# A change to a kernel

A Trainium2 kernel in Tile for eight cores. Each change is traced through the code before it is run; then its result is given, and at the end why.

## The inputs

From the reference program:

~~~python
kernel_name = 'mk_xattn_ffn_d2_seqx_r4_dc2b4e'
~~~

The reference program's inputs, by name, type and shape, before any split over the cores:

~~~text
x: bfloat16 [8, 256, 256]
ctx_1024: bfloat16 [8, 256, 256]
L0_xattn_Wq: bfloat16 [256, 256]
L0_xattn_bq: bfloat16 [256]
L0_xattn_Wk: bfloat16 [256, 256]
L0_xattn_bk: bfloat16 [256]
L0_xattn_Wv: bfloat16 [256, 256]
L0_xattn_bv: bfloat16 [256]
L0_xattn_Wo: bfloat16 [256, 256]
L0_xattn_bo: bfloat16 [256]
L0_ffn_router_weight: bfloat16 [8, 256]
L0_ffn_w1: bfloat16 [8, 512, 256]
L0_ffn_w2: bfloat16 [8, 256, 256]
L1_xattn_Wq: bfloat16 [256, 256]
L1_xattn_bq: bfloat16 [256]
L1_xattn_Wk: bfloat16 [256, 256]
L1_xattn_bk: bfloat16 [256]
L1_xattn_Wv: bfloat16 [256, 256]
L1_xattn_bv: bfloat16 [256]
L1_ffn_router_w: bfloat16 [8, 256]
L1_ffn_actor_w1: bfloat16 [50, 256]
L1_ffn_actor_b1: bfloat16 [50]
L1_ffn_actor_w2: bfloat16 [6, 50]
L1_ffn_actor_b2: bfloat16 [6]
L1_ffn_gate_w: bfloat16 [8, 672, 256]
L1_ffn_up_w: bfloat16 [8, 672, 256]
L1_ffn_down_w: bfloat16 [8, 256, 672]
~~~

## The kernel

This version passes the check below.

~~~python
import concourse.bass as bass
from concourse import mybir
from concourse.masks import make_identity
BF = mybir.dt.bfloat16
H16 = mybir.dt.float16
F = mybir.dt.float32
A = mybir.ActivationFunctionType
AX = mybir.AxisListType
OP = mybir.AluOpType
EPS = 1e-5
RG = [list(range(8))]
def input_shard_spec():
    b = ("core_a", "core_b", "hbm")
    return {"x": (b, None, None), "ctx_1024": (b, None, None)}
def kernel(tc, ins, outs):
    nc = tc.nc
    from contextlib import ExitStack
    with ExitStack() as es:
        cst = es.enter_context(tc.sbuf_pool(name="cst", bufs=1))
        class Stream:
            pass
        S = []
        for t in range(2):
            st = Stream()
            st.t = t
            st.wk = es.enter_context(tc.sbuf_pool(name=f"wk{t}", bufs=1))
            st.wk4 = es.enter_context(tc.sbuf_pool(name=f"wq{t}", bufs=4))
            st.wk8 = es.enter_context(tc.sbuf_pool(name=f"wr{t}", bufs=7))
            st.lg = es.enter_context(tc.psum_pool(name=f"plg{t}", bufs=1))
            S.append(st)
        U = [es.enter_context(tc.psum_pool(name=f"pun{i}", bufs=1)) for i in range(4)]
        tr = es.enter_context(tc.psum_pool(name="ptr", bufs=1))
        pfl = es.enter_context(tc.psum_pool(name="pfl", bufs=1))
        es.enter_context(tc.manual_schedule())
        busy = [None, None]
        used = [0, 0, 0, 0, 0]
        def bank(pool, name, dt=F, own2=False):
            if isinstance(pool, int):
                own = [0, 1] if pool == 0 else [2, 3]
                if busy[1 - pool] is None and not own2:
                    own = [0, 1, 2, 3]
                i = min(own, key=lambda j: used[j])
                used[4] += 1
                used[i] = used[4]
                pool = U[i]
            return pool.tile([128, 512 if dt == F else 1024], dt, tag="b", name=name)
        def full(name):
            ap = ins[name]
            return ap[tuple(slice(None) for _ in ap.shape)]
        def fl2(ap):
            return ap.rearrange("p a b -> p (a b)")
        W = {}
        P0, P1 = "L0_xattn_", "L1_xattn_"
        def mkw(key, eng):
            W[key] = cst.tile([128, 3, 256], BF, name=key)
            eng.memset(W[key][:, 2, :], 0.0)
        def loadw(key, bias, eng, eng2):
            t = W[key]
            eng.dma_start(out=t[:, 0:2, :], in_=full(key).rearrange("(k p) n -> p k n", p=128))
            eng2.dma_start(out=t[0:1, 2, :], in_=full(bias).unsqueeze(0))
        ident1 = cst.tile([128, 1], H16, name="ident1")
        nc.gpsimd.memset(ident1[:], 1.0)
        zer = cst.tile([128, 128], H16, name="zer")
        nc.vector.memset(zer[:], 1.0)
        flb = [None]
        def fill(n, cols=128):
            if flb[0] == "off":
                return
            if flb[0] is None:
                flb[0] = bank(pfl, "flb")
            for _ in range(n):
                nc.tensor.matmul(flb[0][:, 0:cols], zer[:], zer[:, 0:cols], start=True, stop=True, skip_group_check=True)
        ident = cst.tile([128, 128], H16, name="ident")
        make_identity(nc, ident[:])
        xb = cst.tile([128, 2, 256], BF, name="xb")
        ctxT = cst.tile([128, 2, 256], BF, name="ctxT")
        nc.sync.dma_start_transpose(out=ctxT[:], in_=full("ctx_1024").rearrange("o s h -> (o s) h"))
        nc.scalar.dma_start(out=xb[:], in_=full("x").rearrange("o (t p) h -> p (o t) h", p=128))
        VA = {}
        for l in range(2):
            S[l].qb = cst.tile([128, 4, 4, 128], H16, name=f"qb{l}")
            nc.vector.memset(S[l].qb[:].rearrange("p a b c -> p (a b c)"), 0.0)
            VA[l] = cst.tile([128, 2, 16, 17], H16, name=f"VA{l}")
            nc.gpsimd.memset(VA[l][:, :, :, 16:17], 1.0)
        for k in ("Wk", "Wq", "Wv", "Wo"):
            mkw(P0 + k, nc.gpsimd)
        loadw(P0 + "Wk", P0 + "bk", nc.scalar, nc.gpsimd)
        loadw(P0 + "Wq", P0 + "bq", nc.scalar, nc.gpsimd)
        loadw(P0 + "Wv", P0 + "bv", nc.sync, nc.gpsimd)
        loadw(P0 + "Wo", P0 + "bo", nc.sync, nc.gpsimd)
        ones = cst.tile([128, 256], BF, name="ones")
        mhalf = cst.tile([128, 1], F, name="mhalf")
        nc.vector.memset(mhalf[:], -0.5)
        QW, KW, KT = {}, {}, {}
        for l in range(2):
            KW[l] = cst.tile([128, 3, 16, 32], BF, name=f"WkP{l}")
            QW[l] = cst.tile([128, 3, 16, 32], BF, name=f"WqP{l}")
        nc.vector.memset(KW[0][:], 0.0)
        nc.vector.memset(QW[0][:], 0.0)
        nc.vector.memset(ones[:], 1.0)
        w1T, w2T, gT, uT, dT = [], [], [], [], []
        w1f = full("L0_ffn_w1").rearrange("e i h -> (e i) h")
        w2f = full("L0_ffn_w2").rearrange("e h i -> (e h) i")
        gf = full("L1_ffn_gate_w").rearrange("e i h -> (e i) h")
        uf = full("L1_ffn_up_w").rearrange("e i h -> (e i) h")
        df = full("L1_ffn_down_w").rearrange("e h i -> (e h) i")
        def ldT(lst, name, shape, src):
            t = cst.tile(shape, BF, name=f"{name}{len(lst)}")
            nc.sync.dma_start_transpose(out=t[:], in_=src)
            lst.append(t)
        for c in range(4):
            ldT(w1T, "w1T", [128, 2, 1024], w1f[c * 1024:(c + 1) * 1024, :])
            if c % 2 == 0:
                ldT(w2T, "w2T", [128, 2, 1024], w2f[c * 512:c * 512 + 1024, :])
        for c in range(4):
            ldT(gT, "gT", [128, 2, 1344], gf[c * 1344:(c + 1) * 1344, :])
            ldT(uT, "uT", [128, 2, 1344], uf[c * 1344:(c + 1) * 1344, :])
            ldT(dT, "dT", [128, 5, 512], df[c * 512:(c + 1) * 512, 0:640])
        def prep_pads(l, eng, nm):
            dst = (KW if nm == "k" else QW)[l]
            eng.tensor_copy(dst[:, :, :, 0:16], W[f"L{l}_xattn_W{nm}"][:].rearrange("p k (h d) -> p k h d", d=16))
            eng.memset(dst[0:1, 2, :, 16:17], 4.0 if nm == "k" else (-3.0, -4.0)[l])
        def kv_k(l, pool, gp, dve=False):
            if gp == 0:
                KT[l] = cst.tile([128, 4, 256], H16, name=f"KT{l}")
            pt = bank(pool, "kps")
            for gi in range(2):
                g = gp * 2 + gi
                for k in range(3):
                    nc.tensor.matmul(pt[:, gi * 256:(gi + 1) * 256], fl2(KW[l][:, k, 4 * g:4 * g + 4, :]), ctxT[:, k, :] if k < 2 else ones[:], start=(k == 0), stop=(k == 2))
                    if gi * 3 + k < 5:
                        yield
            o = fl2(KT[l][:, 2 * gp:2 * gp + 2, :])
            if dve:
                nc.vector.tensor_scalar(out=o, in0=pt[:], scalar1=0.25, scalar2=None, op0=OP.mult)
            else:
                nc.scalar.activation(o, pt[:], A.Copy, scale=0.25)
            yield
        def kv_v(l, pool):
            va = VA[l]
            pt = bank(pool, "vps")
            for kb in range(2):
                for k in range(3):
                    nc.tensor.matmul(pt[:, kb * 256:(kb + 1) * 256], ctxT[:, k, kb * 128:(kb + 1) * 128] if k < 2 else ones[:, 0:128], W[f"L{l}_xattn_Wv"][:, k, :], start=(k == 0), stop=(k == 2))
                    if kb * 3 + k < 5:
                        yield
            nc.vector.tensor_copy(va[:, :, :, 0:16], pt[:].rearrange("p (k h d) -> p k h d", k=2, d=16))
            yield
        def kv1():
            flb[0] = "off"
            for gp in range(2):
                yield from kv_k(1, pfl, gp, True)
                for _ in range(3):
                    yield
            yield from kv_v(1, pfl)
            flb[0] = None
            yield
            prep_router()
            yield
        tab = ["exp"]
        tiny = cst.tile([128, 1], F, name="tiny")
        def table(name):
            if tab[0] != name:
                nc.scalar.activation(tiny[:], mhalf[:], A.Exp if name == "exp" else A.Silu)
                tab[0] = name
        def evac(o, i, dve):
            if dve:
                nc.vector.tensor_copy(o, i)
            else:
                nc.scalar.activation(o, i, A.Copy)
        rcs = cst.tile([128, 2, 2, 16], F, name="rcs")
        flag = cst.tile([1, 1], mybir.dt.int32, name="flag")
        def safe():
            ok = cst.tile([128, 2, 2, 16], F, name="ok")
            okl = cst.tile([128, 2, 2, 16], F, name="okl")
            for l, lo, hi in ((0, 0.005, 6e4), (1, 0.005, 6e4)):
                nc.vector.tensor_scalar(out=okl[:, l], in0=rcs[:, l], scalar1=1 / hi, scalar2=None, op0=OP.is_gt)
                nc.vector.scalar_tensor_tensor(out=ok[:, l], in0=rcs[:, l], scalar=1 / lo, in1=okl[:, l], op0=OP.is_lt, op1=OP.mult)
            yield
            om = cst.tile([128, 1], F, name="om")
            nc.vector.tensor_reduce(out=om[:], in_=ok[:].rearrange("p a b c -> p (a b c)"), axis=AX.X, op=OP.min)
            omh = cst.tile([128, 1], H16, name="omh")
            nc.vector.tensor_copy(omh[:], om[:])
            yield
            flb[0] = "off"
            fp = bank(pfl, "flagps")
            nc.tensor.matmul(fp[0:1, 0:1], omh[:], ident1[:], start=True, stop=True)
            yield
            nc.vector.tensor_scalar(out=flag[:], in0=fp[0:1, 0:1], scalar1=-1.0, scalar2=128.0, op0=OP.mult, op1=OP.add)
            yield
        def g_max(l, s):
            nm = s.wk.tile([128, 16, 32], H16, name="nm")
            nc.vector.memset(nm[:], 0.0)
            q1 = s.wk.tile([128, 512], F, name="q1")
            nc.vector.tensor_copy(q1[:], s.qps[:])
            for h in range(16):
                sb = bank(s.t, "smax")
                nc.tensor.matmul(sb[:, 0:256], s.qb[:, h % 4, h // 4, :], KT[l][:, h // 4, :], start=True, stop=True)
                nc.vector.tensor_reduce(out=nm[:, h, 16:17], in_=sb[:, 0:256], axis=AX.X, op=OP.max, negate=True)
                yield 0.6
            pt = bank(tr, "nmT", H16)
            for g in range(4):
                nc.tensor.transpose(pt[:, g * 128:(g + 1) * 128], fl2(nm[:, 4 * g:4 * g + 4, :]), ident[:])
            nc.vector.tensor_tensor(out=q1[:], in0=q1[:], in1=pt[:, 0:512], op=OP.add)
            spread(s, q1, True)
            yield 0.6
        trb = [False]
        def take():
            while trb[0]:
                yield 0.15
            trb[0] = True
        def g_ln(s, src, tag, dve=False, tb=None):
            wk = s.wk
            st = wk.tile([128, 6], F, name="st")
            mv = wk.tile([128, 2], F, name="mv")
            nc.vector.bn_stats(st[:], src)
            yield 0.45
            nc.vector.bn_aggr(mv[:], st[:])
            rstd = wk.tile([128, 1], F, name="rstd")
            nc.vector.tensor_scalar(out=mv[:, 1:2], in0=mv[:, 1:2], scalar1=EPS, scalar2=None, op0=OP.add)
            nc.gpsimd.tensor_tensor(out=rstd[:], in0=mv[:, 1:2], in1=mhalf[:], op=OP.pow)
            yield 1.15
            xn = wk.tile([128, 256], H16, name="xn")
            nc.vector.tensor_scalar(out=xn[:], in0=src, scalar1=mv[:, 0:1], scalar2=rstd[:], op0=OP.subtract, op1=OP.mult)
            yield 0.45
            if tb is None:
                yield from take()
            pt = bank(tb or tr, "xTps", H16)
            for k in range(2):
                nc.tensor.transpose(pt[:, k * 128:(k + 1) * 128], xn[:, k * 128:(k + 1) * 128], ident[:])
            yield 0.3
            s.hT = wk.tile([128, 2, 128], H16, name="hT" + tag)
            evac(fl2(s.hT[:]), pt[:, 0:256], dve)
            if tb is None:
                trb[0] = False
            yield 0.4
        def spread(s, ps, dve):
            for j in range(4):
                r = slice(32 * j, 32 * j + 32)
                evac(s.qb[r, j, :, :].rearrange("p g t -> p (g t)"), ps[r, 0:512], j % 2 == 0 if dve is None else dve)
        def g_q(l, s, dve=None):
            yield from take()
            qps = bank(tr, "qps")
            for g in range(4):
                for k in range(3):
                    nc.tensor.matmul(qps[:, g * 128:(g + 1) * 128], fl2(QW[l][:, k, 4 * g:4 * g + 4, :]), s.hT[:, k, :] if k < 2 else ones[:, 0:128], start=(k == 0), stop=(k == 2))
            s.qps = qps
            yield 0.9
            spread(s, qps, dve)
            trb[0] = False
            yield 1.3
        def g_attn(l, s, ahead, side=None, npc=3):
            ops = s.ops = bank(s.lg, "ops")
            sbs = {}
            def scores(b):
                g, kb = b // 2, b % 2
                sb = sbs[b] = bank(s.t, "st", own2=(l == 1))
                nc.tensor.matmul(sb[:].rearrange("p (j t) -> p j t", j=4), KT[l][:, g, kb * 128:(kb + 1) * 128], s.qb[:, :, g, :], start=True, stop=True)
            for b in range(ahead):
                scores(b)
            yield 0.4
            Es = {}
            def av(b):
                g, kb = b // 2, b % 2
                for j in range(4):
                    h = 4 * g + j
                    nc.tensor.matmul(ops[:, h * 17:h * 17 + 17], Es[b][:, j, :], VA[l][:, kb, h, :], start=(b == 0 and j == 0), stop=(kb == 1), skip_group_check=True)
            for b in range(8):
                Es[b] = s.wk4.tile([128, 4, 128], H16, name="E")
                nc.scalar.activation(fl2(Es[b][:]), sbs[b][:], A.Exp)
                if b:
                    av(b - 1)
                if b + ahead < 8:
                    scores(b + ahead)
                elif busy[1 - s.t] is None:
                    fill(4)
                if side is not None:
                    for _ in range(npc):
                        if next(side, "end") == "end":
                            fill(1)
                elif busy[1 - s.t] is None:
                    fill(2)
                yield 0.5
            for _ in side or ():
                pass
            if busy[1 - s.t] is None:
                fill(6)
            av(7)
            yield 0.3
        def g_norm(l, s, src, dve=False):
            wk = s.wk
            ov = s.ops[:, 0:272].rearrange("p (h d) -> p h d", d=17)
            rc = rcs[:, l, s.t, :]
            nc.vector.reciprocal(rc, ov[:, :, 16])
            yield 0.3
            rcb = rc.unsqueeze(2).to_broadcast([128, 16, 16])
            xo = wk.tile([128, 256], F, name=f"xo{l}")
            cx = wk.tile([128, 256], H16 if l == 0 else F, name=f"cx{l}")
            nc.vector.tensor_tensor(out=cx[:].rearrange("p (h d) -> p h d", d=16), in0=ov[:, :, 0:16], in1=rcb, op=OP.mult)
            if l == 0:
                yield 0.5
                yield from take()
                pt = bank(tr, "cTps", H16)
                for k in range(2):
                    nc.tensor.transpose(pt[:, k * 128:(k + 1) * 128], cx[:, k * 128:(k + 1) * 128], ident[:])
                yield 0.3
                cT = wk.tile([128, 2, 128], H16, name="cT")
                evac(fl2(cT[:]), pt[:, 0:256], dve)
                trb[0] = False
                yield 0.4
                yield from take()
                po = bank(tr, "wops")
                for k in range(3):
                    nc.tensor.matmul(po[:, 0:256], cT[:, k, :] if k < 2 else ones[:, 0:128], W["L0_xattn_Wo"][:, k, :], start=(k == 0), stop=(k == 2))
                yield 0.5
                nc.vector.tensor_tensor(out=xo[:], in0=po[:, 0:256], in1=src, op=OP.add)
                trb[0] = False
                yield 0.5
            else:
                nc.vector.tensor_tensor(out=xo[:], in0=cx[:], in1=src, op=OP.add)
                yield 0.8
            s.x = xo[:]
        rT, aT, dL = [], {}, []
        tri = cst.tile([128, 8, 8], F, name="tri")
        rwn = cst.tile([8, 2, 256], BF, name="rwn")
        aw1n = cst.tile([50, 256], BF, name="aw1n")
        aw2n = cst.tile([6, 50], BF, name="aw2n")
        dn = cst.tile([128, 2, 8, 32], BF, name="dn")
        identb = cst.tile([128, 128], BF, name="identb")
        b1z = cst.tile([128, 56], BF, name="b1z")
        def loads2():
            g = nc.gpsimd
            g.dma_start(out=rwn[:, 0, :], in_=full("L0_ffn_router_weight"))
            g.dma_start(out=rwn[:, 1, :], in_=full("L1_ffn_router_w"))
            g.dma_start(out=aw1n[:], in_=full("L1_ffn_actor_w1"))
            g.dma_start(out=aw2n[:], in_=full("L1_ffn_actor_w2"))
            for k in "kvq":
                mkw(P1 + "W" + k, g)
                loadw(P1 + "W" + k, P1 + "b" + k, g, g)
            g.memset(tri[:], 0.0)
            for e in range(1, 8):
                g.memset(tri[:, e, 0:e], 1.0)
            g.memset(KW[1][:], 0.0)
            prep_pads(1, g, "k")
            g.memset(QW[1][:], 0.0)
            g.memset(b1z[:], 0.0)
        def loads3():
            g = nc.gpsimd
            prep_pads(1, g, "q")
            for b in range(2):
                g.dma_start(out=dn[:, b], in_=df[:, 640:672].rearrange("(e b p) i -> b p e i", b=2, p=128)[b])
            g.dma_start(out=b1z[0:1, 0:50], in_=full("L1_ffn_actor_b1").unsqueeze(0))
            g.dma_start(out=b1z[0:1, 50:56], in_=full("L1_ffn_actor_b2").unsqueeze(0))
        def prep_router():
            pt = bank(pfl, "rwps", BF)
            for l in range(2):
                for k in range(2):
                    nc.tensor.transpose(pt[:, (2 * l + k) * 8:(2 * l + k) * 8 + 8], rwn[:, l, k * 128:(k + 1) * 128], identb[0:8, 0:8])
            for k in range(2):
                nc.tensor.transpose(pt[:, 64 + 64 * k:64 + 64 * k + 50], aw1n[:, k * 128:(k + 1) * 128], identb[0:50, 0:50])
            nc.tensor.transpose(pt[0:50, 256:262], aw2n[:], identb[0:6, 0:6])
            r = cst.tile([128, 4, 8], BF, name="rT")
            nc.vector.tensor_copy(fl2(r[:]), pt[:, 0:32])
            rT.append(r)
            a1 = cst.tile([128, 2, 50], BF, name="a1T")
            nc.vector.tensor_copy(a1[:], pt[:, 64:192].rearrange("p (k a) -> p k a", k=2)[:, :, 0:50])
            a2 = cst.tile([50, 6], BF, name="a2T")
            nc.vector.tensor_scalar(out=a2[:], in0=pt[0:50, 256:262], scalar1=0.5, scalar2=None, op0=OP.mult)
            aT["1"], aT["2"] = a1, a2
        def prep_dl():
            flb[0] = None
            pt = bank(pfl, "dlps", BF)
            for gq in range(2):
                for b in range(2):
                    nc.tensor.transpose(pt[:, (gq * 2 + b) * 128:(gq * 2 + b) * 128 + 128], fl2(dn[:, b, 4 * gq:4 * gq + 4, :]), identb[:])
            d = cst.tile([128, 2, 256], BF, name="dL")
            nc.vector.tensor_copy(fl2(d[:]), pt[:, 0:512])
            dL.append(d)
        def bcast(s):
            sch = s.wk.tile([128, 8], H16, name="sch")
            nc.vector.tensor_copy(sch[:], s.sc[:])
            yield
            sb8 = s.wk.tile([128, 8, 128], H16, name="sb8")
            for hf in range(2):
                bp = bank(s.lg, "bps")
                for ei in range(4):
                    nc.tensor.matmul(bp[:, ei * 128:(ei + 1) * 128], sch[:, hf * 4 + ei:hf * 4 + ei + 1].to_broadcast([128, 128]), ident[:], start=True, stop=True)
                nc.scalar.activation(fl2(sb8[:, hf * 4:hf * 4 + 4, :]), bp[:], A.Copy)
                yield
            return sb8
        def g_router(l, s):
            wk, hT = s.wk, s.hT
            lp = bank(s.lg, "lps")
            for k in range(2):
                nc.tensor.matmul(lp[:, 0:8], hT[:, k, :], rT[0][:, 2 * l + k, :], start=(k == 0), stop=(k == 1))
            lg = wk.tile([128, 8], F, name="lg")
            nc.vector.tensor_copy(lg[:], lp[:, 0:8])
            yield
            if l == 1:
                ap = bank(s.lg, "aps")
                for k in range(2):
                    nc.tensor.matmul(ap[0:50, 0:128], aT["1"][:, k, :], hT[:, k, :], start=(k == 0), stop=False)
                nc.tensor.matmul(ap[0:50, 0:128], b1z[:, 0:50], ones[:, 0:128], start=False, stop=True)
            m8 = wk.tile([128, 1], F, name="m8")
            nc.vector.tensor_reduce(out=m8[:], in_=lg[:], axis=AX.X, op=OP.max)
            gt = wk.tile([128, 8, 8], F, name="gt")
            eq = wk.tile([128, 8, 8], F, name="eq")
            lj = lg[:].unsqueeze(1).to_broadcast([128, 8, 8])
            le = lg[:].unsqueeze(2).to_broadcast([128, 8, 8])
            nc.vector.tensor_tensor(out=eq[:], in0=lj, in1=le, op=OP.is_equal)
            nc.vector.tensor_tensor(out=gt[:], in0=lj, in1=le, op=OP.is_gt)
            nc.gpsimd.tensor_tensor(out=eq[:], in0=eq[:], in1=tri[:], op=OP.mult)
            nc.gpsimd.tensor_tensor(out=gt[:], in0=gt[:], in1=eq[:], op=OP.add)
            ld = wk.tile([128, 8], F, name="ld")
            nc.vector.tensor_scalar(out=ld[:], in0=lg[:], scalar1=m8[:], scalar2=None, op0=OP.subtract)
            yield
            th = wk.tile([128, 8], F, name="th")
            nc.scalar.activation(th[:], ld[:], A.Tanh, scale=0.5)
            if l == 1:
                ax = wk.tile([50, 128], F, name="ax")
                nc.vector.tensor_copy(ax[:], ap[0:50, 0:128])
                a2 = wk.tile([50, 128], F, name="a2")
                nc.gpsimd.tensor_tensor(out=a2[:], in0=ax[:], in1=ax[:], op=OP.mult)
                nc.gpsimd.tensor_scalar(out=a2[:], in0=a2[:], scalar1=0.044715, scalar2=1.0, op0=OP.mult, op1=OP.add)
                nc.gpsimd.tensor_tensor(out=a2[:], in0=a2[:], in1=ax[:], op=OP.mult)
            yield
            dd = wk.tile([128, 8], F, name="dd")
            rk = wk.tile([128, 8], F, name="rk")
            nc.vector.tensor_scalar(out=dd[:], in0=th[:], scalar1=-1.0, scalar2=1.0, op0=OP.mult, op1=OP.add)
            nc.vector.tensor_reduce(out=rk[:], in_=gt[:], axis=AX.X, op=OP.add)
            nc.vector.reciprocal(dd[:], dd[:])
            yield
            ex = wk.tile([128, 8], F, name="ex")
            nc.vector.scalar_tensor_tensor(out=ex[:], in0=th[:], scalar=1.0, in1=dd[:], op0=OP.add, op1=OP.mult)
            cb = wk.tile([128, 8], F, name="cb")
            sm = wk.tile([128, 1], F, name="sm")
            rsm = wk.tile([128, 1], F, name="rsm")
            sc = wk.tile([128, 8], F, name="sc")
            if l == 0:
                yield
                nc.vector.scalar_tensor_tensor(out=cb[:], in0=rk[:], scalar=1.5, in1=ex[:], op0=OP.is_lt, op1=OP.mult)
                yield
                nc.vector.tensor_reduce(out=sm[:], in_=cb[:], axis=AX.X, op=OP.add)
                nc.vector.reciprocal(rsm[:], sm[:])
                nc.vector.tensor_scalar(out=sc[:], in0=cb[:], scalar1=rsm[:], scalar2=None, op0=OP.mult)
                s.sc = sc
                s.sb8 = yield from bcast(s)
                return
            nc.scalar.activation(a2[:], a2[:], A.Tanh, scale=0.7978845608028654)
            yield
            nc.vector.tensor_reduce(out=sm[:], in_=ex[:], axis=AX.X, op=OP.add)
            ag = wk.tile([50, 128], H16, name="ag")
            nc.vector.scalar_tensor_tensor(out=ag[:], in0=a2[:], scalar=1.0, in1=ax[:], op0=OP.add, op1=OP.mult)
            al = wk.tile([128, 8], F, name="al")
            nc.gpsimd.memset(al[:], -1e30)
            nc.vector.reciprocal(rsm[:], sm[:])
            yield
            ap = bank(s.lg, "alps")
            nc.tensor.matmul(ap[:, 0:6], ag[:], aT["2"][:], start=True, stop=False)
            nc.tensor.matmul(ap[:, 0:6], ones[:, 0:128], b1z[:, 50:56], start=False, stop=True)
            yield
            nc.vector.tensor_scalar(out=al[:, 0:6], in0=ap[:, 0:6], scalar1=-30.0, scalar2=30.0, op0=OP.max, op1=OP.min)
            yield
            mx = wk.tile([128, 8], F, name="mx")
            mi = wk.tile([128, 8], mybir.dt.uint32, name="mi")
            nc.vector.max(mx[:], al[:])
            nc.vector.max_index(mi[:], mx[:], al[:])
            yield
            kf = wk.tile([128, 1], F, name="kf")
            nc.vector.tensor_copy(kf[:], mi[:, 0:1])
            nc.vector.scalar_tensor_tensor(out=cb[:], in0=rk[:], scalar=kf[:], in1=ex[:], op0=OP.is_le, op1=OP.mult)
            nc.vector.tensor_scalar(out=sc[:], in0=cb[:], scalar1=rsm[:], scalar2=None, op0=OP.mult)
            s.sc = sc
            sb8 = yield from bcast(s)
            scr = wk.tile([128, 8, 32], H16, name="scr")
            nc.gpsimd.tensor_copy(scr[:], sc[:].unsqueeze(2).to_broadcast([128, 8, 32]))
            yield
            yield
            bp = bank(s.lg, "bp")
            for gq in range(2):
                nc.tensor.matmul(bp[:, gq * 128:gq * 128 + 128], fl2(scr[:, 4 * gq:4 * gq + 4, :]), ident[:], start=True, stop=True)
            yield
            s.sbc = wk.tile([128, 256], H16, name="sbc")
            nc.scalar.activation(s.sbc[:], bp[:, 0:256], A.Copy)
            s.sb8 = sb8
        def mgu(l, e, b):
            if l == 0:
                c = (e % 2) * 512 + b * 128
                w = w1T[e // 2]
                return [w[:, k, c:c + 128] for k in range(2)], [w[:, k, c + 256:c + 384] for k in range(2)], w2T[e // 4][:, b, (e % 4) * 256:(e % 4) * 256 + 256]
            c, ei = e // 2, e % 2
            o = ei * 672 + b * 128
            return [gT[c][:, k, o:o + 128] for k in range(2)], [uT[c][:, k, o:o + 128] for k in range(2)], dT[c][:, b, ei * 256:ei * 256 + 256]
        def sig(s_, ps, tanh):
            s = s_.wk4.tile([128, 256], H16, name="s")
            if not tanh:
                nc.scalar.activation(s[:], ps[:, 0:256], A.Silu)
            else:
                nc.scalar.activation(s[:], ps[:, 0:256], A.Tanh, scale=0.5)
            return s, ps, tanh
        def mul(s_, spt):
            s, ps, tanh = spt
            a = s_.wk8.tile([128, 256], H16, name="a")
            if not tanh:
                nc.vector.tensor_tensor(out=a[:], in0=s[:], in1=ps[:, 256:512], op=OP.mult)
            else:
                p = s_.wk4.tile([128, 256], H16, name="p")
                nc.vector.scalar_tensor_tensor(out=p[:], in0=s[:], scalar=1.0, in1=ps[:, 0:256], op0=OP.add, op1=OP.mult)
                nc.vector.scalar_tensor_tensor(out=a[:], in0=p[:], scalar=0.5, in1=ps[:, 256:512], op0=OP.mult, op1=OP.mult)
            return a
        def g_units(l, s, dst):
            hT, src = s.hT, s.x
            rg = g_router(l, s)
            next(rg)
            nbk = 2 if l == 0 else 5
            s.sc = s.sb8 = None
            blocks = [(e, b) for e in range(8) for b in range(nbk)]
            nu = len(blocks) // 2
            As, wss, sg = {}, {}, {}
            todo, pend = [], []
            y = []
            def scale(u, eng=nc.gpsimd):
                a, e0, e1 = As[u], blocks[2 * u][0], blocks[2 * u + 1][0]
                sb = s.sb8[:, e0:e0 + 1, :].to_broadcast([128, 2, 128]) if e0 == e1 else s.sb8[:, e0:e1 + 1, :]
                a2 = s.wk8.tile([128, 2, 128], H16, name="a2s")
                eng.tensor_tensor(out=a2[:], in0=a[:].rearrange("p (b t) -> p b t", b=2), in1=sb, op=OP.mult)
                As[u] = a2
            def down(u):
                if not y:
                    y.append(bank(s.lg, "y"))
                for ii in range(2):
                    nc.tensor.matmul(y[0][:, 0:256], As[u][:, ii, :], wss[u][ii][2], start=(u == 0 and ii == 0), stop=(l == 0 and u == nu - 1 and ii == 1))
            for u in range(nu):
                ps = bank(s.t, "gu")
                ws = wss[u] = [mgu(l, *blocks[2 * u + ii]) for ii in range(2)]
                for wi in range(2):
                    for ii in range(2):
                        c = wi * 256 + ii * 128
                        for k in range(2):
                            nc.tensor.matmul(ps[:, c:c + 128], ws[ii][wi][k], hT[:, k, :], start=(k == 0), stop=(k == 1))
                sg[u] = sig(s, ps, tab[0] == "exp")
                if u:
                    As[u - 1] = mul(s, sg[u - 1])
                next(rg, None)
                for _ in range(2):
                    if pend and (len(pend) > 2 or len(todo) > 4):
                        down(pend.pop(0))
                if s.sb8 is not None:
                    for _ in range(2):
                        if len(todo) > 0:
                            scale(todo[0])
                            pend.append(todo.pop(0))
                if u:
                    todo.append(u - 1)
                yield 0.65
                if s.sb8 is None:
                    next(rg, None)
            As[nu - 1] = mul(s, sg[nu - 1])
            todo.append(nu - 1)
            for _ in rg:
                pass
            if l == 1:
                ps = bank(s.t, "gul")
                for gq in range(2):
                    for ei in range(4):
                        e = 4 * gq + ei
                        c, o = e // 2, (e % 2) * 672 + 640
                        r = slice(32 * ei, 32 * ei + 32)
                        for wi, w in enumerate((gT, uT)):
                            sl = slice(wi * 256 + gq * 128, wi * 256 + gq * 128 + 128)
                            for k in range(2):
                                nc.tensor.matmul(ps[r, sl], w[c][:, k, o:o + 32], hT[:, k, :], start=(k == 0), stop=(k == 1), tile_position=(0, 32 * ei), skip_group_check=True)
                a = mul(s, sig(s, ps, tab[0] == "exp"))
            for u in todo:
                scale(u, nc.vector)
                pend.append(u)
            if l == 1:
                a2 = s.wk.tile([128, 256], H16, name="aL")
                nc.vector.tensor_tensor(out=a2[:], in0=a[:], in1=s.sbc[:], op=OP.mult)
            for u in pend:
                down(u)
            if l == 1:
                for gq in range(2):
                    nc.tensor.matmul(y[0][:, 0:256], a2[:, gq * 128:gq * 128 + 128], dL[0][:, gq, :], start=False, stop=(gq == 1))
            nc.vector.tensor_tensor(out=dst, in0=y[0][:, 0:256], in1=src, op=OP.add)
            s.x = dst
            yield 0.8
        mine = cst.tile([128, 2, 256], BF, name="mine")
        every = cst.tile([128, 8, 512], BF, name="every")
        def wide(s, g):
            busy[s.t] = "wide"
            yield from g
            busy[s.t] = None
        def chain(s, g):
            for d in g:
                if busy[1 - s.t] is None:
                    fill(int(NFC * d))
                yield d
        NFC = 10
        def seg(*gens):
            clk = [0.0] * len(gens)
            live = [True] * len(gens)
            while live[0]:
                i = min((i for i in range(len(gens)) if live[i]), key=lambda i: clk[i])
                try:
                    clk[i] += next(gens[i])
                except StopIteration:
                    live[i] = False
        def cat(*gens):
            for g in gens:
                yield from g() if callable(g) else g
        def slow(g):
            for _ in g:
                yield 1.5
        def do(f):
            def g():
                f()
                return
                yield
            return g
        A_, B_ = S
        fill(70)
        lnA, lnB = g_ln(A_, xb[:, 0, :], "a", True), g_ln(B_, xb[:, 1, :], "a", True, B_.lg)
        next(lnA)
        next(lnB)
        next(lnA)
        next(lnB)
        prep_pads(0, nc.vector, "k")
        next(lnA)
        for _ in kv_k(0, U[0], 0):
            pass
        next(lnA)
        next(lnA)
        prep_pads(0, nc.vector, "q")
        for _ in kv_k(0, U[1], 1):
            pass
        next(lnB)
        for _ in kv_v(0, U[2]):
            pass
        for _ in g_q(0, A_):
            pass
        loads2()
        next(lnB)
        next(lnB)
        nc.vector.tensor_copy(identb[:], ident[:])
        fill(8)
        def rest():
            for _ in range(2):
                yield
            prep_router()
        x2 = [s.wk.tile([128, 256], F, name="x2") for s in S]
        g = wide(A_, g_attn(0, A_, 3))
        next(g)
        for _ in g_q(0, B_, True):
            pass
        for _ in g:
            pass
        ca = cat(lambda: chain(A_, g_norm(0, A_, xb[:, 0, :], True)), lambda: chain(A_, g_ln(A_, A_.x, "m", True)))
        cb_ = wide(B_, g_attn(0, B_, 3, kv1(), 4))
        seg(cb_, ca)
        table("silu")
        loads3()
        cb_ = cat(lambda: chain(B_, g_norm(0, B_, xb[:, 1, :])), lambda: chain(B_, g_ln(B_, B_.x, "m")))
        seg(ca, cb_)
        ua = wide(A_, g_units(0, A_, x2[0][:]))
        seg(ua, cb_)
        for _ in cb_:
            pass
        ca = cat(lambda: chain(A_, g_ln(A_, A_.x, "a")), do(lambda: table("exp")), lambda: chain(A_, g_q(1, A_)), lambda: wide(A_, g_attn(1, A_, 2)),
                 lambda: chain(A_, g_norm(1, A_, A_.x)), do(prep_dl), lambda: chain(A_, g_ln(A_, A_.x, "m")))
        ub = wide(B_, g_units(0, B_, x2[1][:]))
        seg(ub, ca)
        cb_ = cat(lambda: chain(B_, g_ln(B_, B_.x, "a")), lambda: chain(B_, g_q(1, B_)), lambda: wide(B_, g_attn(1, B_, 2)),
                  do(lambda: table("silu")), lambda: chain(B_, g_norm(1, B_, B_.x)), lambda: chain(B_, g_ln(B_, B_.x, "m")))
        seg(ca, cb_)
        ua = wide(A_, g_units(1, A_, mine[:, 0, :]))
        sf = safe()
        seg(cb_, ua)
        ub = wide(B_, g_units(1, B_, mine[:, 1, :]))
        seg(ub, ua, slow(sf))
        for _ in ua:
            pass
        fv = nc.values_load(flag[0:1, 0:1], min_val=0, max_val=128)
        with tc.If(fv > 0):
            busy[0] = busy[1] = "again"
            tab[0] = "exp"
            for s in S:
                s.x = xb[:, s.t, :]
                for l in range(2):
                    dst = x2[s.t][:] if l == 0 else mine[:, s.t, :]
                    for f in (lambda: g_ln(s, s.x, "a"), lambda: g_q(l, s), lambda: g_max(l, s), lambda: g_attn(l, s, 1),
                              lambda: g_norm(l, s, s.x), lambda: g_ln(s, s.x, "m"), lambda: g_units(l, s, dst)):
                        for _ in f():
                            pass
        mf = mine[:].rearrange("p t h -> p (t h)")
        with tc.collective(replica_groups=RG, shared_outs=[every[:]], sems=1) as cc:
            (recv,) = cc.sems
            inc = cc.remote_dma_broadcast_einops(every[:], mf, remote_sem=recv, repeat="R p f -> S p R f")
            cc.wait_inc(recv, inc, acquire=[every[:]])
        o = outs[0][:, :, :].rearrange("r (t p) h -> p r t h", p=128)
        ev = every[:].rearrange("p r (t h) -> p r t h", t=2)
        for t in range(2):
            (nc.sync if t == 0 else nc.scalar).dma_start(out=o[:, :, t, :], in_=ev[:, :, t, :])
~~~

## The check

Each version is built for the chip and then run in the instruction-level simulator with its race detector on. The run must end, and the outputs must be finite and agree with the reference within bounds. A version can fail by a data race, a semaphore race, a deadlock, NaN or inf, wrong values, a read of memory that it has not written, or a refusal by the build. The simulator fills memory that was never written with NaN and refuses most reads of bytes that still belong to an earlier tile. Tile gives a tile its slot at its first write; tiles of one tag take their slots in the order in which the code first writes them, while other ready work may be reordered; a deadlock over slots is found when the kernel is built. The race detector takes semaphore waits and drains, with what follows from them, as order. Queue order serves between TensorE's matmuls and transposes, except in the row-tile case below; on another engine it does not order a compute instruction's write after an earlier compute instruction's read, whatever the distance. It also counts as data races, when nothing orders them, two engines on one PSUM bank and 32-partition quadrant, reads included; two matmuls from different row tiles of one tiling mode into one bank and quadrant; and two Pool instructions in which different Q7 cores both read or both write the same 16 partitions, the cores being counted from each operand's start partition. A wait on an engine's compute instruction covers its earlier compute instructions. Most reads of SBUF or PSUM bytes last written under another tensor's name are refused, padding included.

## Change 1, to the kernel above

~~~diff
--- before.py
+++ after.py
@@ -50,6 +50,7 @@
         def fl2(ap):
             return ap.rearrange("p a b -> p (a b)")
         W = {}
+        QW, KW, KB = {}, {}, {}
         P0, P1 = "L0_xattn_", "L1_xattn_"
         def mkw(key, eng):
             W[key] = cst.tile([128, 3, 256], BF, name=key)
@@ -78,26 +79,27 @@
         nc.scalar.dma_start(out=xb[:], in_=full("x").rearrange("o (t p) h -> p (o t) h", p=128))
         VA = {}
         for l in range(2):
-            S[l].qb = cst.tile([128, 4, 4, 128], H16, name=f"qb{l}")
-            nc.vector.memset(S[l].qb[:].rearrange("p a b c -> p (a b c)"), 0.0)
             VA[l] = cst.tile([128, 2, 16, 17], H16, name=f"VA{l}")
             nc.gpsimd.memset(VA[l][:, :, :, 16:17], 1.0)
         for k in ("Wk", "Wq", "Wv", "Wo"):
             mkw(P0 + k, nc.gpsimd)
         loadw(P0 + "Wk", P0 + "bk", nc.scalar, nc.gpsimd)
         loadw(P0 + "Wq", P0 + "bq", nc.scalar, nc.gpsimd)
+        QW[0] = cst.tile([128, 3, 16, 32], BF, name="WqP0")
+        nc.gpsimd.memset(QW[0][:], 0.0)
         loadw(P0 + "Wv", P0 + "bv", nc.sync, nc.gpsimd)
         loadw(P0 + "Wo", P0 + "bo", nc.sync, nc.gpsimd)
         ones = cst.tile([128, 256], BF, name="ones")
         mhalf = cst.tile([128, 1], F, name="mhalf")
         nc.vector.memset(mhalf[:], -0.5)
-        QW, KW, KT = {}, {}, {}
         for l in range(2):
             KW[l] = cst.tile([128, 3, 16, 32], BF, name=f"WkP{l}")
-            QW[l] = cst.tile([128, 3, 16, 32], BF, name=f"WqP{l}")
+            if l == 1:
+                QW[l] = cst.tile([128, 3, 16, 32], BF, name="WqP1")
+            KB[l] = cst.tile([128, 4, 4, 256], H16, name=f"KB{l}")
         nc.vector.memset(KW[0][:], 0.0)
-        nc.vector.memset(QW[0][:], 0.0)
         nc.vector.memset(ones[:], 1.0)
+        nc.vector.memset(KB[0][:].rearrange("p a b c -> p (a b c)"), 0.0)
         w1T, w2T, gT, uT, dT = [], [], [], [], []
         w1f = full("L0_ffn_w1").rearrange("e i h -> (e i) h")
         w2f = full("L0_ffn_w2").rearrange("e h i -> (e h) i")
@@ -121,8 +123,6 @@
             eng.tensor_copy(dst[:, :, :, 0:16], W[f"L{l}_xattn_W{nm}"][:].rearrange("p k (h d) -> p k h d", d=16))
             eng.memset(dst[0:1, 2, :, 16:17], 4.0 if nm == "k" else (-3.0, -4.0)[l])
         def kv_k(l, pool, gp, dve=False):
-            if gp == 0:
-                KT[l] = cst.tile([128, 4, 256], H16, name=f"KT{l}")
             pt = bank(pool, "kps")
             for gi in range(2):
                 g = gp * 2 + gi
@@ -130,11 +130,17 @@
                     nc.tensor.matmul(pt[:, gi * 256:(gi + 1) * 256], fl2(KW[l][:, k, 4 * g:4 * g + 4, :]), ctxT[:, k, :] if k < 2 else ones[:], start=(k == 0), stop=(k == 2))
                     if gi * 3 + k < 5:
                         yield
-            o = fl2(KT[l][:, 2 * gp:2 * gp + 2, :])
+            yield
+            kt = S[0].wk.tile([128, 2, 256], H16, name="kt")
             if dve:
-                nc.vector.tensor_scalar(out=o, in0=pt[:], scalar1=0.25, scalar2=None, op0=OP.mult)
+                nc.vector.tensor_scalar(out=fl2(kt[:]), in0=pt[:], scalar1=0.25, scalar2=None, op0=OP.mult)
             else:
-                nc.scalar.activation(o, pt[:], A.Copy, scale=0.25)
+                nc.scalar.activation(fl2(kt[:]), pt[:], A.Copy, scale=0.25)
+            yield
+            for j in range(4):
+                r = slice(32 * j, 32 * j + 32)
+                eng = nc.gpsimd if l == 1 else nc.vector
+                eng.tensor_copy(KB[l][r, 2 * gp:2 * gp + 2, j, :], kt[r, :, :])
             yield
         def kv_v(l, pool):
             va = VA[l]
@@ -144,6 +150,7 @@
                     nc.tensor.matmul(pt[:, kb * 256:(kb + 1) * 256], ctxT[:, k, kb * 128:(kb + 1) * 128] if k < 2 else ones[:, 0:128], W[f"L{l}_xattn_Wv"][:, k, :], start=(k == 0), stop=(k == 2))
                     if kb * 3 + k < 5:
                         yield
+            yield
             nc.vector.tensor_copy(va[:, :, :, 0:16], pt[:].rearrange("p (k h d) -> p k h d", k=2, d=16))
             yield
         def kv1():
@@ -191,18 +198,17 @@
         def g_max(l, s):
             nm = s.wk.tile([128, 16, 32], H16, name="nm")
             nc.vector.memset(nm[:], 0.0)
-            q1 = s.wk.tile([128, 512], F, name="q1")
-            nc.vector.tensor_copy(q1[:], s.qps[:])
+            q1 = s.q1
             for h in range(16):
                 sb = bank(s.t, "smax")
-                nc.tensor.matmul(sb[:, 0:256], s.qb[:, h % 4, h // 4, :], KT[l][:, h // 4, :], start=True, stop=True)
+                nc.tensor.matmul(sb[:, 0:256], q1[:, h // 4, :], KB[l][:, h // 4, h % 4, :], start=True, stop=True)
                 nc.vector.tensor_reduce(out=nm[:, h, 16:17], in_=sb[:, 0:256], axis=AX.X, op=OP.max, negate=True)
                 yield 0.6
             pt = bank(tr, "nmT", H16)
             for g in range(4):
                 nc.tensor.transpose(pt[:, g * 128:(g + 1) * 128], fl2(nm[:, 4 * g:4 * g + 4, :]), ident[:])
-            nc.vector.tensor_tensor(out=q1[:], in0=q1[:], in1=pt[:, 0:512], op=OP.add)
-            spread(s, q1, True)
+            s.q1 = s.wk.tile([128, 4, 128], H16, name="q2")
+            nc.vector.tensor_tensor(out=fl2(s.q1[:]), in0=fl2(q1[:]), in1=pt[:, 0:512], op=OP.add)
             yield 0.6
         trb = [False]
         def take():
@@ -234,28 +240,25 @@
             if tb is None:
                 trb[0] = False
             yield 0.4
-        def spread(s, ps, dve):
-            for j in range(4):
-                r = slice(32 * j, 32 * j + 32)
-                evac(s.qb[r, j, :, :].rearrange("p g t -> p (g t)"), ps[r, 0:512], j % 2 == 0 if dve is None else dve)
-        def g_q(l, s, dve=None):
+        def g_q(l, s, dve=False):
             yield from take()
             qps = bank(tr, "qps")
             for g in range(4):
                 for k in range(3):
                     nc.tensor.matmul(qps[:, g * 128:(g + 1) * 128], fl2(QW[l][:, k, 4 * g:4 * g + 4, :]), s.hT[:, k, :] if k < 2 else ones[:, 0:128], start=(k == 0), stop=(k == 2))
-            s.qps = qps
             yield 0.9
-            spread(s, qps, dve)
+            s.q1 = s.wk.tile([128, 4, 128], H16, name="q1")
+            evac(fl2(s.q1[:]), qps[:], dve)
             trb[0] = False
-            yield 1.3
+            yield 0.7
         def g_attn(l, s, ahead, side=None, npc=3):
             ops = s.ops = bank(s.lg, "ops")
             sbs = {}
             def scores(b):
                 g, kb = b // 2, b % 2
                 sb = sbs[b] = bank(s.t, "st", own2=(l == 1))
-                nc.tensor.matmul(sb[:].rearrange("p (j t) -> p j t", j=4), KT[l][:, g, kb * 128:(kb + 1) * 128], s.qb[:, :, g, :], start=True, stop=True)
+                for j in range(4):
+                    nc.tensor.matmul(sb[:, j * 128:(j + 1) * 128], KB[l][:, g, j, kb * 128:(kb + 1) * 128], s.q1[:, g, :], start=True, stop=True)
             for b in range(ahead):
                 scores(b)
             yield 0.4
@@ -382,7 +385,9 @@
             yield
             sb8 = s.wk.tile([128, 8, 128], H16, name="sb8")
             for hf in range(2):
-                bp = bank(s.lg, "bps")
+                if hf == 1 and flb[0] != "off":
+                    flb[0] = None
+                bp = bank(pfl if hf else s.lg, "bps")
                 for ei in range(4):
                     nc.tensor.matmul(bp[:, ei * 128:(ei + 1) * 128], sch[:, hf * 4 + ei:hf * 4 + ei + 1].to_broadcast([128, 128]), ident[:], start=True, stop=True)
                 nc.scalar.activation(fl2(sb8[:, hf * 4:hf * 4 + 4, :]), bp[:], A.Copy)
@@ -651,6 +656,7 @@
         x2 = [s.wk.tile([128, 256], F, name="x2") for s in S]
         g = wide(A_, g_attn(0, A_, 3))
         next(g)
+        nc.vector.memset(KB[1][:].rearrange("p a b c -> p (a b c)"), 0.0)
         for _ in g_q(0, B_, True):
             pass
         for _ in g:
~~~

### Trace

1. The hunks in order.
   - The dictionaries move and `KB` is added; `KT` goes.
   - `S[l].qb` and its memsets go. `QW[0]` is memset on Pool, and `KB[0]` on VectorE.
   - `kv_k` evacuates into `kt` (tag "kt", `S[0].wk`, one slot) and copies four 32-partition strips into `KB[l]`. These run on VectorE for layer 0 and on Pool for layer 1.
   - `kv_v` gains a yield.
   - `g_max` reads `s.q1` and `KB` and writes a new tile under tag "q2".
   - `spread` goes. `g_q` writes `s.q1` and its last yield becomes 0.7.
   - `scores` becomes four matmuls into one `st` bank.
   - `bcast` puts its second half in `pfl` (tag "b", one slot).
   - `KB[1]` is memset on VectorE during layer 0 attention.

2. Does every byte of `KB` have a writer before it is read? `KB[0]` is memset whole before any `kv_k`, and the strips overwrite the rows of head j. `KB[1]` is memset after `next(g)`, ahead of `kv1()`, which runs inside B's later attention. Both writers use the same tile, so write-after-write is tracked across VectorE and Pool. The first read is `scores` of each layer, which comes later. Closed.

3. Is the score arithmetic the same? Formerly the zeros lay in `qb`; now they lie in `KB[:, g, j, :]`, so K=128 sums only rows 32j to 32j+31 of head 4g+j. Row 16 of each strip still carries the constant product, since the `KW` and `QW` pads are unchanged. The output columns are j*128 to j*128+127, as `Es[b][:, j, :]` expects. Each of the four matmuls is started alone and nothing accumulates across them, so clearing bits over the bank costs no data. This agrees with the Trainium skill's PSUM page, where `first_mm` clears bits and not data.

4. Is `kt` reused too early? gp=1 writes the same slot; its evacuation waits for the copies of gp=0. In the prologue each `kv_k` is exhausted before the next. In `kv1` they run in sequence, and leftovers are drained by `for _ in side or ()`. Closed.

5. Do the Pool strip copies clash with other Pool work? They start at partitions 0, 32, 64 and 96, whereas the other printed Pool operands start at 0. Counted from the start partition, core 0 writes 32..47 for j=1, and core 2 does so in `prep_pads(1, g, "q")`. No tile is common to these. Whether the detector requires the same bytes is not decided by the code; a possible data race remains, and it would be found only in a run.

6. `pfl` has one slot. Who holds it when `bcast` takes it with hf=1? In `kv1` the state is "off", but that generator is drained before any `g_units`. `prep_router` and `prep_dl` allocate, write and read without a yield between. `fill` re-allocates after `flb[0] = None`. These close.

7. The remaining user is `safe()`: `flb[0] = "off"`, `fp = bank(pfl, "flagps")`, a matmul, then `yield`, and only then the read `nc.vector.tensor_scalar(out=flag[:], in0=fp[0:1, 0:1], ...)`. Can a `bps` tile be asked for between the two? `slow` gives each step 1.5, so in `seg(ub, ua, slow(sf))` the steps run at 0, 1.5, 3.0 (the matmul) and 4.5 (the flag read).

8. B's `bcast` time. Router chunks for l=1: 1 `lg`, 2 `ap`/`ld`, 3 `th`, 4 `dd`, 5 `ex`, 6 `ag`, 7 `alps`, 8 the clip, 9 `max_index`, 10 `kf` and `sch`, 11 hf=0, 12 hf=1. `g_units` spends chunk 1 before the loop, chunk 2+2u in the body of trip u, and chunk 3+2u after its yield while `s.sb8` is None. Chunk 12 falls in the body of u=5, at clock 5*0.65 = 3.25. That lies between 3.0 and 4.5, so `bank(pfl, "bps")` is requested while `fp` still awaits its VectorE read. With "off" the guard merely leaves `flb` alone; it does not keep `bcast` off the bank.

9. The `bps` matmuls on TensorE must then wait for the release of `fp`, which needs the flag read. Does VectorE reach the flag read? B's u=6 at 3.9 issues `mul(s, sg[5])`. The gate matmuls and `sig` for 5 were issued before `bps` in the body of u=5, so that one can finish. B alone makes no cycle.

10. What does A put on VectorE in that window? Its position has to be counted.
    - `seg(ub, ca)` for layer 0 lasts 8*0.65+0.8 = 6.0. `ca` spends 2.75 on the norm and 1.6 on `g_q`, begins attention at 4.35, and has done b=0..2 by 6.0.
    - `seg(ca, cb_)`: A has b=3..7 (2.5), 0.3, 1.1 and 2.75, ending at 6.65. B meanwhile does the norm, q and b=0..3.
    - `seg(cb_, ua)`: B has b=4..7 (2.0), 0.3, 1.1, 2.75, ending at 6.15. A runs trips at 0, 0.65, ..., 5.85, that is u=0..9.
    - In the last `seg`, A's u=10 is at 0, u=15 at 3.25 and u=16 at 3.9. On a tie the lower index goes first, so B's u=5 precedes A's u=15.

11. The resulting orders under `tc.manual_schedule()`: TensorE has `fp` matmul, B's gu 5, `bps`, A's gu 15, B's gu 6, A's gu 16. VectorE has B's `mul` 5, then A's `mul` 15 (in trip 16 at 3.9), then the flag read at 4.5. A's `mul` 15 needs `sig` 15 on ScalarE, which needs A's gu 15, behind `bps` on TensorE. `bps` needs the flag read, which is behind `mul` 15 on VectorE. In addition `sig` 15 follows the `bps` copy on ScalarE. The ring closes. Under `tc.manual_schedule()` each engine issues its instructions in the order in which the kernel wrote them, so no engine passes its blocked instruction.

12. Do the former placements avoid this? Formerly both halves of `bps` were in `s.lg`, so nothing but `fp` entered `pfl` in that window. The ring is new.

13. Weighing: the slot cycle follows from counted clocks and issue orders and is found at the build, before any run. The Pool partition question of step 5 is only possible and could be met only in the simulator. The escape is a builder that moves the flag read ahead of A's `mul`, which manual scheduling speaks against. The forecast is a deadlock over the single `pfl` slot.

Verdict before the run: it deadlocks (chance of passing: 8 in 100).

### Result

The version deadlocked.

~~~text
concourse.bass_interp.DeadlockException: Deadlock detected!
Tile bps_1995 (needed by I-1996, InstMatmult from kernel.py::392) is waiting for a slot of tag 'b' of pool 'pfl' (bufs=1); all of that tag's slots are held by flagps_1973.
If the tiles on a line above must be live at the same time, raise bufs= for their tag or give some of them another tag.
Core 0, ins I-1997, InstMatmult from kernel.py::392 deadlocked waiting for instruction I-1996, InstMatmult from kernel.py::392 to start in instruction I-1997
Core 0, ins I-1998, InstMatmult from kernel.py::392 deadlocked waiting for instruction I-1997, InstMatmult from kernel.py::392 to start in instruction I-1998
Core 0, ins I-2000, InstActivation from kernel.py::393 deadlocked waiting for instruction I-1997, InstMatmult from kernel.py::392 to complete in instruction I-2000
Core 0, ins I-2000, InstActivation from kernel.py::393 deadlocked waiting for instruction I-1999, InstMatmult from kernel.py::392 to complete in instruction I-2000
Core 0, ins I-2000, InstActivation from kernel.py::393 deadlocked waiting for instruction I-1998, InstMatmult 
~~~

## Why change 1 failed

Another version passed the same check. Against the failing version:

~~~diff
--- before.py
+++ after.py
@@ -190,7 +190,7 @@
             nc.vector.tensor_copy(omh[:], om[:])
             yield
             flb[0] = "off"
-            fp = bank(pfl, "flagps")
+            fp = bank(tr, "flagps")
             nc.tensor.matmul(fp[0:1, 0:1], omh[:], ident1[:], start=True, stop=True)
             yield
             nc.vector.tensor_scalar(out=flag[:], in0=fp[0:1, 0:1], scalar1=-1.0, scalar2=128.0, op0=OP.mult, op1=OP.add)
~~~

The message has `bps_1995` waiting for the one slot of tag 'b' in pool 'pfl', held by `flagps_1973`. The change causes this with `bp = bank(pfl if hf else s.lg, "bps")`: the second half of `bcast` now asks for the bank that `safe()` takes with `fp = bank(pfl, "flagps")`. The guard `flb[0] != "off"` only decides whether `flb` is reset; it does not keep `bcast` off the bank.

In `seg(ub, ua, slow(sf))`, `safe()` issues the flag matmul at 3.0 and its VectorE read at 4.5. B's layer 1 router reaches its twelfth chunk, hf=1, in trip u=5 at 5*0.65 = 3.25.

The printed message is cut off before the ring closes, so the rest is likely, from the code. Under `tc.manual_schedule()`, A's trip 15 puts its `gu` matmuls behind `bps` on TensorE. Its trip 16, at 3.9, puts `mul` of unit 15 on VectorE ahead of the flag read. That `mul` needs those matmuls through `sig`, `bps` needs the slot, and the slot needs the flag read. The slot rule comes from the message; the order comes from the code.

The repair's `bank(tr, "flagps")` cures it: the flag no longer holds `pfl`, and no `g_ln` or `g_q`, the main users of `tr`, is running in that last `seg`.

On a chip. The build stops while the instructions are being ordered, so no program exists and nothing reaches a chip.

The trace in hindsight. Steps 7, 8 and 11 decided it. Recounted: hf=1 is router chunk 12, 2+2*5, at 3.25; `fp` is written at 3.0 and read at 4.5. A has done attention b=0..2 by 6.0, its next segment ends at 6.65, B's ends at 6.15 after A's trips 0 to 9, and A's u=15 comes at 3.25 and u=16 at 3.9. Step 11's TensorE order leaves out the hf=0 `bps` matmuls before gu 5, which does not alter the ring. The message confirms tile and holder; the VectorE part of the ring is not in its printed portion. Step 5's doubt about the Pool strip copies: the same copies stand in the passing version, where the detector raised nothing.

To carry over. When a change sends a tile into a one-slot pool, list every other user of that pool and clock whether one holds the slot across a yield; then check whether its releasing read is queued behind work that needs the new tile.
